# A change to a kernel

A Trainium2 kernel in raw Bass. Each change is traced through the code before it is run; then its result is given, and at the end why.

## The inputs

From the reference program:

~~~python
kernel_name = 'mk_conv_seq_d4_conv_nhwc512_r4_fe2bd6'
~~~

The reference program's inputs, by name, type and shape:

~~~text
x: float32 [8, 16, 16, 128]
L0_conv_Wq: float32 [128, 16]
L0_conv_bq: float32 [16]
L0_conv_Wk: float32 [128, 16]
L0_conv_bk: float32 [16]
L0_conv_Wv: float32 [128, 128]
L0_conv_bv: float32 [128]
L0_conv_gamma: float32 [1]
L1_conv_w1: float32 [2, 8, 16, 16]
L1_conv_b1: float32 [2, 8, 16]
L1_conv_w2: float32 [2, 8, 16, 16]
L1_conv_b2: float32 [2, 8, 16]
L2_conv_Wq: float32 [128, 16]
L2_conv_bq: float32 [16]
L2_conv_Wk: float32 [128, 16]
L2_conv_bk: float32 [16]
L2_conv_Wv: float32 [128, 128]
L2_conv_bv: float32 [128]
L2_conv_gamma: float32 [1]
L3_conv_gn_gamma: float32 [128]
L3_conv_gn_beta: float32 [128]
L3_conv_wq: float32 [128, 128]
L3_conv_bq: float32 [128]
L3_conv_wk: float32 [128, 128]
L3_conv_bk: float32 [128]
L3_conv_wv: float32 [128, 128]
L3_conv_bv: float32 [128]
L3_conv_wo: float32 [128, 128]
L3_conv_bo: float32 [128]
~~~

## The kernel

This version passes the check below. Parts that the changes do not touch are left out, as marked.

~~~python
from collections import namedtuple
from contextlib import ExitStack
import numpy as np
import concourse.bass as bass
from concourse import mybir
BATCH, HEIGHT, WIDTH, C = 8, 16, 16, 128
TOKENS = HEIGHT * WIDTH
TILE = 128
TILES = TOKENS // TILE
LAYERS = 4
MIXER, NORMED = 1, 3
CQ = C // 8
CV = C + 1
BLOCKS, BS = 8, 16
GROUPS = 32
SHRINK = 0.01
WARM_UP = 3
EPS = 1e-6
SCALE3 = 1.0 / float(np.sqrt(np.float32(C)))
FMAX = 3.0e38
ROWS = [[0, 8, 1, 2, 3, 13, 14, 15], [4, 5, 6, 7, 9, 10, 11, 12]]
XT_LOADS = [(0, 1), (1, 2), (2, 4), (4, BATCH)]
X_LOADS = [(0, 2), (2, BATCH)]
FIXED = 4
HALF = (TILE // 2 + FIXED // 2, TILE // 2)
SUMS = sum(HALF)
FREQ = 2 * SUMS
# ... lines 28 to 46 left out
    def cas(a, n):
        t = 2.0 * np.pi * ((a % n) / n)
        return np.cos(t) + np.sin(t)
# ... lines 50 to 67 left out
CONSTANTS = ["cas", "forward", "backward", "mask", "half_average"]
CONSTANT_WIDTHS = [C, FREQ, TILES * TILE, C, C]
Job = namedtuple("Job", "layer image")
JOBS = [Job(layer, image) for layer in range(LAYERS) for image in range(BATCH)]
DRAIN = 3
def job_at(slot, back):
    return JOBS[slot - back] if 0 <= slot - back < len(JOBS) else None
def attends(job):
    return job is not None and job.layer != MIXER
def mixes(job):
    return job is not None and job.layer == MIXER
def scales(job):
    return attends(job) and job.layer > MIXER
def nth(job):
    before = job.layer - (job.layer > MIXER)
    return (0 if mixes(job) else before * BATCH) + job.image + 1
PREPARED = {1: "weights2", 2: "weights3", 3: "values3", 4: "bias3",
            5: "mixer0", 6: "mixer1", 7: "mixer2", 8: "mixer3"}
WHEN = {name: k + 1 for k, name in enumerate(PREPARED.values())}
PAIR = 2
def completed_pair(job):
    if job is None or job.layer != NORMED - 1 or job.image % PAIR != PAIR - 1:
        return None
    return job.image // PAIR
SMALL_AT = {0: 0, 2: 3 * C + 1}
SMALL_WIDTH = 2 * (3 * C + 1)
COLUMNS = ["b1k", "b1n", "b2k", "b2n", "gn_gamma", "gn_beta", "bq3", "bv3",
           "gamma0", "gamma2"]
def build(nc, x_rows_d, x_t_d, ident_columns_d, constants_d, small_d, values0_d, values_d,
          blocks_d, layer3_d, out):
    fp32 = mybir.dt.float32
    ALU = mybir.AluOpType
    ACT = mybir.ActivationFunctionType
    ctx = ExitStack()
    with ctx:
        def sb(name, shape):
            return ctx.enter_context(nc.sbuf_tensor(name, shape, fp32))
        def sem(name):
            return ctx.enter_context(nc.semaphore(name))
        ident_columns = sb("ident_columns", [C, C + len(COLUMNS)])
        ident = ident_columns[:, 0:C]
        column = {n: ident_columns[:, C + k:C + k + 1] for k, n in enumerate(COLUMNS)}
        constants = sb("constants", [C, sum(CONSTANT_WIDTHS)])
        at, views = 0, {}
        for name, width in zip(CONSTANTS, CONSTANT_WIDTHS):
            views[name] = constants[:, at:at + width]
            at += width
        small = sb("small", [CQ, SMALL_WIDTH])
        values0 = sb("values0", [C, 2 * C])
        values = sb("values", [C, 3 * C])
        blocks = sb("blocks", [C, 2, 3, BS])
        layer3 = sb("layer3", [C, 4 * C + 1])
        uw = {n: sb(f"uw{n}", [C, C + 1]) for n in (0, 2, 3)}
        vw = {n: sb(f"vw{n}", [C, CV]) for n in (0, 2, 3)}
        vb = {n: sb(f"vb{n}", [C, CV]) for n in (0, 2, 3)}
        bq3_rows = sb("bq3_rows", [C, C])
# ... lines 124 to 139 left out
        negated = sb("negated", [TILE, 2, TILES, TOKENS])
        lowest = sb("lowest", [TILE, 2, TILES])
# ... lines 142 to 167 left out
        banks = ctx.enter_context(nc.psum_tensor("banks", [128, 8, 512], fp32))
        def half(job):
            return job.image % 2
        def energy_bank(job):
            return banks[:, half(job), :]
        u_bank, z_bank = banks[:, 2, 0:TOKENS], banks[:, 2, 0:FREQ]
        value_bank, w_bank = banks[:, 3, 0:TILES * CV], banks[:, 3, 0:FREQ]
        mixed_bank, g_bank = banks[:, 4, 0:TOKENS], banks[:, 4, 0:TOKENS]
        probs_t_bank, y_bank = banks[:, 5, :], banks[:, 5, 0:TOKENS]
        back_bank = banks[:, 6, 0:TOKENS]
        turned_bank = banks[:, 7, 0:TOKENS]
        prepared_bank = banks[:, 7, 0:C + 3]
        mean_bank, variance_bank = banks[:, 7, 0:PAIR], banks[:, 7, PAIR:2 * PAIR]
        ident_loaded = sem("ident_loaded")
        small_loaded = sem("small_loaded")
        values0_loaded = sem("values0_loaded")
        values_loaded = sem("values_loaded")
        blocks_loaded = sem("blocks_loaded")
# ... lines 186 to 188 left out
        x_loaded = [sem(f"x_loaded{k}") for k in range(len(X_LOADS))]
        stored = sem("stored")
        warm_up_ready = sem("warm_up_ready")
        weights0_psum = sem("weights0_psum")
        prepared_psum = sem("prepared_psum")
        weights_ready = {n: sem(f"weights_ready{n}") for n in (0, 2, 3)}
        rows3_ready = sem("rows3_ready")
        halves_made = sem("halves_made")
        diagonal_ready = sem("diagonal_ready")
        mixer_ready = sem("mixer_ready")
        pool_constants = sem("pool_constants")
        u_psum, u_ready = sem("u_psum"), sem("u_ready")
        v_psum, v_ready = sem("v_psum"), sem("v_ready")
        energy_psum, negated_ready = sem("energy_psum"), sem("negated_ready")
# ... lines 203 to 206 left out
        layer_done = {n: sem(f"layer_done{n}") for n in range(LAYERS)}
        z_psum, z_ready = sem("z_psum"), sem("z_ready")
# ... lines 209 to 213 left out
        turned_psum, turned_ready = sem("turned_psum"), sem("turned_ready")
        stats_ready, mean_sum_ready = sem("stats_ready"), sem("mean_sum_ready")
        group_mean_psum, group_mean_ready = sem("group_mean_psum"), sem("group_mean_ready")
        spread_steps, spread_ready = sem("spread_steps"), sem("spread_ready")
        variance_psum, group_var_ready = sem("variance_psum"), sem("group_var_ready")
        scale_steps, normed_ready = sem("scale_steps"), sem("normed_ready")
        def channels_first(job):
            if job.layer == 0:
                return xt_in[:, job.image, :]
            if job.layer == NORMED:
                return normed[:, job.image % 4, :]
            return stream[:, job.image, :]
        def wait_channels_first(engine, job):
            if job.layer == 0:
                engine.wait_ge(xt_loaded[[e > job.image for _, e in XT_LOADS].index(True)], 16)
            elif job.layer == NORMED:
                engine.wait_ge(normed_ready, job.image + 1)
            else:
                engine.wait_ge(layer_done[MIXER], job.image + 1)
# ... lines 233 to 235 left out
        def flat(t):
            return t.rearrange("p t k -> p (t k)")
        def halves(columns):
            return columns.rearrange("p (a b) -> p a b", a=2)
        block = ctx.enter_context(nc.Block())
        def load_xt(engine, k):
            begin, end = XT_LOADS[k]
            engine.dma_start(flat(xt_in[:, begin:end]),
                             x_t_d[:, begin * TOKENS:end * TOKENS]).then_inc(xt_loaded[k], 16)
        def load_x(engine, k):
            begin, end = X_LOADS[k]
            at = TILES * C
            engine.dma_start(rows[:, begin:end].rearrange("p b t c -> p (b t c)"),
                             x_rows_d[:, begin * at:end * at]).then_inc(x_loaded[k], 16)
        def store(engine, i, at, tokens):
            engine.dma_start(out[:, i, at:at + tokens],
                             stream[:, i, at:at + tokens]).then_inc(stored, 16)
        @block.sync
        def _(sp):
            sp.dma_start(small[:, :], small_d).then_inc(small_loaded, 16)
            for k in range(len(XT_LOADS)):
                load_xt(sp, k)
            sp.dma_start(blocks[:, :, :, :], blocks_d).then_inc(blocks_loaded, 16)
            sp.dma_start(constants[:, :], constants_d).then_inc(constants_loaded, 16)
            for i in range(BATCH - 1):
                sp.wait_ge(layer_done[NORMED], i + 1)
                store(sp, i, 0, TOKENS)
            sp.wait_ge(layer_done[NORMED], BATCH)
            store(sp, BATCH - 1, 0, TILE)
            sp.wait_ge(stored, (BATCH + 1) * 16)
# ... lines 266 to 346 left out
            def slot(now):
                ahead, back1 = job_at(now, -1), job_at(now, 1)
                spread_pair, scale_pair = (completed_pair(job_at(now, k)) for k in (5, 6))
                if spread_pair is not None:
                    channel_spreads(spread_pair)
                if scale_pair is not None:
                    norm_scales(scale_pair)
                if ahead is not None and ahead.layer == NORMED:
                    normalize(ahead)
                if scales(back1):
                    scale_probs(back1)
# ... lines 358 to 364 left out
        def _(pe):
            def small_products(b, wq_t, bk_wk_t, bq, bq_rows):
                bk, wk_t = bk_wk_t[:, 0:1], bk_wk_t[:, 1:C + 1]
                nc.tensor.matmul(b[:, 0:C + 1], wq_t, bk_wk_t, start=True, stop=True)
                nc.tensor.matmul(b[:, C + 1:C + 2], wk_t, bq, start=True, stop=True)
                return nc.tensor.matmul(b[:, C + 2:C + 3], bq_rows, bk, start=True, stop=True)
            def plain_products(n, b):
                parts = small[:, SMALL_AT[n]:SMALL_AT[n] + SMALL_WIDTH // 2]
                return small_products(b, parts[:, 0:C], parts[:, C:2 * C + 1],
                                      parts[:, 2 * C + 1:2 * C + 2], parts[:, 2 * C + 1:3 * C + 1])
            def prepare(name):
                b = prepared_bank
                wv_t, wo = layer3[:, 2 * C + 1:3 * C + 1], layer3[:, 3 * C + 1:4 * C + 1]
                cas = views["cas"]
                a2, a2_t, b2_t = diagonal[:, 0, 1], diagonal[:, 0, 2], diagonal[:, 1, 2]
                if name == "weights2":
                    pe.wait_ge(weights_ready[0], 3)
                    mm = plain_products(2, b)
                elif name == "weights3":
                    pe.wait_ge(weights_ready[2], 3)
                    pe.wait_ge(layer3_loaded, 16)
                    pe.wait_ge(ident_loaded, 16)
                    pe.wait_ge(rows3_ready, 2)
                    mm = small_products(b, layer3[:, 0:C], layer3[:, C:2 * C + 1], column["bq3"],
                                        bq3_rows[:, :])
                elif name == "values3":
                    pe.wait_ge(weights_ready[3], 3)
                    mm = nc.tensor.matmul(b[:, 0:C], wv_t, wo, start=True, stop=True)
                elif name == "bias3":
                    pe.wait_ge(weights_ready[3], 4)
                    mm = nc.tensor.matmul(b[:, 0:C], bv3_rows[:, :], wo, start=True, stop=True)
                elif name == "mixer0":
                    pe.wait_ge(diagonal_ready, 7)
                    pe.wait_ge(weights_ready[3], 5)
                    mm = nc.tensor.matmul(b[:, 0:C], cas, diagonal[:, 0, 0], start=True, stop=True)
                elif name == "mixer1":
                    pe.wait_ge(mixer_ready, 1)
                    mm = nc.tensor.matmul(b[:, 0:C], cas, diagonal[:, 1, 0], start=True, stop=True)
                elif name == "mixer2":
                    pe.wait_ge(mixer_ready, 2)
                    mm = nc.tensor.matmul(b[:, 0:C], a2_t, i_plus_b[:, :], start=True, stop=True)
                else:
                    pe.wait_ge(mixer_ready, 3)
                    nc.tensor.matmul(b[:, 0:C], b2_t, i_plus_b[:, :], start=True, stop=False)
                    nc.tensor.matmul(b[:, 0:C], ident, a2, start=False, stop=True)
                    mm = nc.tensor.matmul(b[:, C:C + 1], i_plus_b[:, :], column["b2k"],
                                          start=True, stop=True)
                mm.then_inc(prepared_psum, 1)
            def project_u(job):
                wait_channels_first(pe, job)
                if job.image == 0:
                    pe.wait_ge(weights_ready[job.layer], 1)
                if job == Job(MIXER + 1, 0):
                    pe.wait_ge(z_ready, BATCH)
                elif nth(job) > 1:
                    pe.wait_ge(u_ready, nth(job) - 1)
                nc.tensor.matmul(u_bank, uw[job.layer][:, 0:C], channels_first(job),
                                 start=True, stop=True).then_inc(u_psum, 1)
            def project_v(job):
                if job.image == 0:
                    pe.wait_ge(weights_ready[job.layer], 5)
                if job == Job(MIXER + 1, 0):
                    pe.wait_ge(first_ready, BATCH)
                elif nth(job) > 1:
                    pe.wait_ge(v_ready, nth(job) - 1)
                for tile in range(TILES):
                    mm = nc.tensor.matmul(value_bank[:, tile * CV:(tile + 1) * CV],
                                          channels_first(job)[:, tile * TILE:(tile + 1) * TILE],
                                          vw[job.layer][:, :], start=True, stop=True)
                mm.then_inc(v_psum, 1)
            def energies(job):
                pe.wait_ge(u_ready, nth(job))
                for tile in range(TILES):
                    mm = nc.tensor.matmul(
                        energy_bank(job)[:, tile * TOKENS:(tile + 1) * TOKENS],
                        u[:, half(job), tile, :], channels_first(job), start=True, stop=True)
                mm.then_inc(energy_psum, 1)
            def transpose_probs(job):
                if job == JOBS[0]:
# ... lines 444 to 482 left out
            def forward_tokens(job):
                i = job.image
                pe.wait_ge(layer_done[0], i + 1)
                if i == 0:
                    pe.wait_ge(constants_loaded, 16)
                    pe.wait_ge(u_ready, BATCH)
                sums_and_differences = halves(z_bank)
                at = 0
                for tile in range(TILES):
                    pairs = HALF[tile]
# ... lines 493 to 539 left out
            def backward_tokens(job):
# ... lines 541 to 544 left out
                for tile in range(TILES):
                    mm = nc.tensor.matmul(back_bank[:, tile * TILE:(tile + 1) * TILE],
                                          g[:, half(job), tile, :],
                                          views["backward"][:, tile * TILE:(tile + 1) * TILE],
                                          start=True, stop=True)
                mm.then_inc(back_psum, 1)
            def turn(job):
                i = job.image
                if i == 0:
                    pe.wait_ge(mixer_ready, 6)
                else:
                    pe.wait_ge(turned_ready, i)
                for tile in range(TILES):
                    mm = nc.tensor.transpose(turned_bank[:, tile * TILE:(tile + 1) * TILE],
                                             rows[:, i, tile, :], ident)
                mm.then_inc(turned_psum, 1)
            def group_means(pair):
                pe.wait_ge(mean_sum_ready, pair + 1)
                if pair > 0:
                    pe.wait_ge(group_var_ready, pair)
                nc.tensor.matmul(mean_bank, views["half_average"],
                                 mean_sum[:, pair * PAIR:(pair + 1) * PAIR],
                                 start=True, stop=True).then_inc(group_mean_psum, 1)
            def group_variances(pair):
                pe.wait_ge(spread_ready, pair + 1)
                pe.wait_ge(group_mean_ready, pair + 1)
                nc.tensor.matmul(variance_bank, views["half_average"],
                                 spread[:, pair * PAIR:(pair + 1) * PAIR],
                                 start=True, stop=True).then_inc(variance_psum, 1)
            def slot(now):
                this, back1, back2, back3, back4, back5 = (job_at(now, k) for k in range(6))
                if mixes(this):
                    forward_tokens(this)
                if attends(back1):
                    energies(back1)
                if mixes(back3):
                    backward_channels(back3)
                if mixes(back2):
                    second_product(back2)
                if attends(this):
                    project_u(this)
                if attends(back3):
                    mix_values(back3)
                if mixes(this):
                    first_product(this)
                if attends(this):
                    project_v(this)
                if mixes(back3):
                    turn(back3)
                    backward_tokens(back3)
                if attends(back2):
                    transpose_probs(back2)
                if completed_pair(back4) is not None:
                    group_means(completed_pair(back4))
                if completed_pair(back5) is not None:
                    group_variances(completed_pair(back5))
                if now in PREPARED:
                    prepare(PREPARED[now])
            pe.wait_ge(warm_up_ready, 1)
            for _ in range(WARM_UP):
                nc.tensor.matmul(banks[:, 0, 0:TOKENS], warm_up[:, 0:C], warm_up[:, :],
                                 start=True, stop=True)
            pe.wait_ge(small_loaded, 16)
            plain_products(0, prepared_bank).then_inc(weights0_psum, 1)
            for now in range(len(JOBS) + DRAIN):
                slot(now)
        @block.scalar
        def _(act):
            def move_u(job):
                act.wait_ge(u_psum, nth(job))
                nc.scalar.activation(flat(u[:, half(job)]), u_bank, ACT.Identity,
                                     bias=uw[job.layer][:, C:C + 1]).then_inc(u_ready, 1)
            def exponents(job):
                for tile in range(TILES):
                    act.wait_ge(negated_ready, (nth(job) - 1) * TILES + tile + 1)
                    if tile == 0 and nth(job) > 2:
                        act.wait_ge(inverse_ready, (nth(job) - 2) * TILES)
                    nc.scalar.activation(probs[:, half(job), tile, :], negated[:, half(job), tile, :],
                                         ACT.Exp, bias=lowest[:, half(job), tile:tile + 1],
                                         scale=-1.0,
                                         accum_out=total[:, half(job), tile:tile + 1]).then_inc(
                                             probs_ready, 1)
# ... lines 627 to 649 left out
            def slot(now):
                this, back1, back2, back3 = (job_at(now, k) for k in range(4))
                if attends(back3):
                    move_probs(back3)
                if mixes(this):
                    move_z(this)
                if mixes(back3):
                    move_g(back3)
                if attends(this):
                    move_u(this)
                if attends(back1):
                    exponents(back1)
                if mixes(back2):
                    shrink_top(back2)
                if mixes(this):
                    move_of_sums(this)
                if mixes(back3):
                    move_turned(back3)
# ... lines 668 to 671 left out
            load_x(act, 0)
            act.dma_start(values[:, :], values_d).then_inc(values_loaded, 16)
            act.dma_start(layer3[:, :], layer3_d).then_inc(layer3_loaded, 16)
            load_x(act, 1)
            for now in range(len(JOBS) + DRAIN):
                slot(now)
            act.wait_ge(layer_done[NORMED], BATCH)
            store(act, BATCH - 1, TILE, TILE)
        @block.vector
        def _(dve):
            def attention_weights(n, b):
                s = SCALE3 if n == 3 else 1.0
                nc.vector.tensor_scalar(uw[n][:, :], b[:, 1:C + 2], -s, None,
                                        ALU.mult).then_inc(weights_ready[n], 1)
                nc.vector.tensor_scalar(vw[n][:, C:CV], b[:, 0:1], s, None,
                                        ALU.mult).then_inc(weights_ready[n], 1)
                nc.vector.tensor_scalar(vb[n][:, C:CV], b[:, C + 2:C + 3], s, None,
                                        ALU.mult).then_inc(weights_ready[n], 1)
            def gated_values(n):
                loaded = values0 if n == 0 else values
                gamma = column["gamma0" if n == 0 else "gamma2"]
                dve.wait_ge(values0_loaded if n == 0 else values_loaded, 16)
                nc.vector.tensor_scalar(vw[n][:, 0:C], loaded[:, 0:C], gamma, None,
                                        ALU.mult).then_inc(weights_ready[n], 1)
                nc.vector.tensor_scalar(vb[n][:, 0:C], loaded[:, C:2 * C], gamma,
                                        None, ALU.mult).then_inc(weights_ready[n], 1)
            def take_prepared(name):
                dve.wait_ge(prepared_psum, WHEN[name])
                b = prepared_bank
                if name == "weights2":
                    attention_weights(2, b)
                elif name == "weights3":
                    attention_weights(3, b)
                elif name == "values3":
                    nc.vector.tensor_copy(vw[3][:, 0:C], b[:, 0:C]).then_inc(weights_ready[3], 1)
                elif name == "bias3":
                    dve.wait_ge(values_loaded, 16)
                    nc.vector.tensor_tensor(vb[3][:, 0:C], b[:, 0:C], values[:, 2 * C:3 * C],
                                            ALU.add).then_inc(weights_ready[3], 1)
# ... lines 711 to 715 left out
                        nc.vector.tensor_scalar(y_bias[:, k:k + 1], b[:, C:C + 1], column["b2n"],
                                                sign * SHRINK, ALU.add, ALU.add).then_inc(
                                                    mixer_ready, 1)
            def move_v(job):
                if job.image == 0:
                    dve.wait_ge(weights_ready[job.layer], 5)
                dve.wait_ge(v_psum, nth(job))
                nc.vector.tensor_tensor(
                    v[:, job.image % 4], value_bank.rearrange("p (t k) -> p t k", t=TILES),
                    vb[job.layer][:, :].unsqueeze(1).to_broadcast([TILE, TILES, CV]),
                    ALU.add).then_inc(v_ready, 1)
            def negate_energies(job):
                dve.wait_ge(v_ready, nth(job))
                dve.wait_ge(energy_psum, nth(job))
                for tile in range(TILES):
                    nc.vector.tensor_scalar(
                        negated[:, half(job), tile, :],
                        energy_bank(job)[:, tile * TOKENS:(tile + 1) * TOKENS],
                        v[:, job.image % 4, tile, C:CV], FMAX, ALU.subtract, ALU.min,
                        accum_out=lowest[:, half(job), tile:tile + 1]).then_inc(negated_ready, 1)
            def invert_total(job, tile):
                dve.wait_ge(probs_ready, (nth(job) - 1) * TILES + tile + 1)
# ... lines 738 to 763 left out
            def sum_means(pair):
                this = slice(pair * PAIR, (pair + 1) * PAIR)
                dve.wait_ge(stats_ready, (pair + 1) * PAIR)
                nc.vector.tensor_tensor(mean_sum[:, this], stats[:, this, 0, 1],
                                        stats[:, this, 1, 1], ALU.add).then_inc(mean_sum_ready, 1)
            def move_means(pair):
                dve.wait_ge(group_mean_psum, pair + 1)
                nc.vector.tensor_copy(group_mean[:, pair * PAIR:(pair + 1) * PAIR],
                                      mean_bank).then_inc(group_mean_ready, 1)
            def shifted_variance(pair):
                dve.wait_ge(variance_psum, pair + 1)
                nc.vector.tensor_scalar(group_var[:, pair * PAIR:(pair + 1) * PAIR],
                                        variance_bank, EPS, None,
                                        ALU.add).then_inc(group_var_ready, 1)
            def shrink(job):
                i = job.image
                dve.wait_ge(y_top_ready, i + 1)
                if i == 0:
                    dve.wait_ge(mixer_ready, 6)
                nc.vector.scalar_tensor_tensor(
                    y[:, half(job)], y_bank, y_bias[:, 1:2], y_top[:, half(job)], ALU.add,
                    ALU.min).then_inc(y_ready, 1)
# ... lines 786 to 808 left out
            def slot(now):
                this, back1, back2, back3 = (job_at(now, k) for k in range(4))
                moved_pair, shifted_pair = (completed_pair(job_at(now, k)) for k in (5, 6))
                if moved_pair is not None:
                    move_means(moved_pair)
                if shifted_pair is not None:
                    shifted_variance(shifted_pair)
                if attends(back1):
                    negate_energies(back1)
                if attends(back3):
                    add_residual(back3)
                if attends(back1):
                    invert_total(back1, 0)
                if mixes(back2):
                    shrink(back2)
                if attends(this):
                    move_v(this)
                if attends(back1):
                    invert_total(back1, 1)
                if mixes(this):
                    partners_results(this)
                    activate(this)
                if back3 is not None and back3.layer == NORMED - 1:
                    channel_stats(back3)
                if completed_pair(back3) is not None:
                    sum_means(completed_pair(back3))
                if mixes(back3):
                    add_turned(back3)
                if now in PREPARED:
                    take_prepared(PREPARED[now])
                if now == 2:
                    gated_values(2)
            nc.vector.memset(warm_up[:, :], 0.0).then_inc(warm_up_ready, 1)
            dve.wait_ge(weights0_psum, 1)
            attention_weights(0, prepared_bank)
            dve.wait_ge(ident_loaded, 16)
            gated_values(0)
            for now in range(len(JOBS) + DRAIN):
                slot(now)
def kernel(**inputs):
# ... lines 849 to 851 left out
    tables = {k: t.astype(np.float32) for k, t in shape_constants().items()}
    def side_by_side(parts):
        return np.ascontiguousarray(np.concatenate(parts, axis=1))
    def small(n):
        bq, bk = a[f"L{n}_conv_bq"], a[f"L{n}_conv_bk"]
        return [a[f"L{n}_conv_Wq"].T, bk[:, None], a[f"L{n}_conv_Wk"].T,
                np.broadcast_to(bq[:, None], (CQ, C))]
    def rows(bias):
        return np.broadcast_to(bias[None, :], (C, C))
    def stacked(w):
        return w.transpose(1, 2, 0, 3).reshape(C, 2, BS)
    w1, w2 = a["L1_conv_w1"], a["L1_conv_w2"]
    b1, b2 = a["L1_conv_b1"].reshape(2, C), a["L1_conv_b2"].reshape(2, C)
    cols = [b1[0], b1[1], b2[0], b2[1], a["L3_conv_gn_gamma"], a["L3_conv_gn_beta"],
            a["L3_conv_bq"], a["L3_conv_bv"],
            np.broadcast_to(a["L0_conv_gamma"], (C,)), np.broadcast_to(a["L2_conv_gamma"], (C,))]
    x = a["x"][:, np.array(ROWS)].reshape(BATCH, TILES, TILE, C)
    arrays = {
        "x_rows": np.ascontiguousarray(x.transpose(2, 0, 1, 3)).reshape(TILE, -1),
        "x_t": np.ascontiguousarray(x.transpose(3, 0, 1, 2)).reshape(C, -1),
        "ident_columns": side_by_side([tables["ident"], np.stack(cols, axis=1)]),
        "constants": side_by_side([tables[n] for n in CONSTANTS]),
        "small": side_by_side(small(0) + small(2)),
        "values0": side_by_side([a["L0_conv_Wv"], rows(a["L0_conv_bv"])]),
        "values": side_by_side([a["L2_conv_Wv"], rows(a["L2_conv_bv"]),
                                rows(a["L3_conv_bo"])]),
# ... lines 878 to 883 left out
    args = [nc.dram_tensor(f"in_{n}", t.shape, mybir.dt.float32, kind="ExternalInput").ap()
            for n, t in arrays.items()]
    out = nc.dram_tensor("out", (C, BATCH, TOKENS), mybir.dt.float32,
# ... lines 887 to 892 left out
~~~

## The check

Each version is built for the chip and then run in the instruction-level simulator with its race detector on. The run must end, and the outputs must be finite and agree with the reference within bounds. A version can fail by a data race, a semaphore race, a deadlock, NaN or inf, wrong values, a read of memory that it has not written, or a refusal by the build. The simulator fills memory that was never written with NaN and refuses most reads of bytes that still belong to an earlier tile. The race detector takes semaphore waits and drains, with what follows from them, as order. Queue order serves between TensorE's matmuls and transposes, except in the row-tile case below; on another engine it does not order a compute instruction's write after an earlier compute instruction's read, whatever the distance. It also counts as data races, when nothing orders them, two engines on one PSUM bank and 32-partition quadrant, reads included; two matmuls from different row tiles of one tiling mode into one bank and quadrant; and two Pool instructions in which different Q7 cores both read or both write the same 16 partitions, the cores being counted from each operand's start partition. A wait on an engine's compute instruction covers its earlier compute instructions. Most reads of SBUF or PSUM bytes last written under another tensor's name are refused, padding included.

## Change 1, to the kernel above

~~~diff
--- before.py
+++ after.py
@@ -81,19 +81,27 @@
 def nth(job):
     before = job.layer - (job.layer > MIXER)
     return (0 if mixes(job) else before * BATCH) + job.image + 1
-PREPARED = {1: "weights2", 2: "weights3", 3: "values3", 4: "bias3",
-            5: "mixer0", 6: "mixer1", 7: "mixer2", 8: "mixer3"}
-WHEN = {name: k + 1 for k, name in enumerate(PREPARED.values())}
+PREPARED = {1: "weights3", 2: "values3", 3: "bias3",
+            4: "mixer0", 5: "mixer1", 6: "mixer2", 7: "mixer3"}
 PAIR = 2
+MEANS_AT = 4
 def completed_pair(job):
     if job is None or job.layer != NORMED - 1 or job.image % PAIR != PAIR - 1:
         return None
     return job.image // PAIR
-SMALL_AT = {0: 0, 2: 3 * C + 1}
-SMALL_WIDTH = 2 * (3 * C + 1)
+GROUP = 32
+GROUPED = C // GROUP
 COLUMNS = ["b1k", "b1n", "b2k", "b2n", "gn_gamma", "gn_beta", "bq3", "bv3",
-           "gamma0", "gamma2"]
-def build(nc, x_rows_d, x_t_d, ident_columns_d, constants_d, small_d, values0_d, values_d,
+           "gamma0", "gamma2", "bq0", "bk0", "bq2", "bk2"]
+def sides_until(slot):
+    made = [now for now in PREPARED]
+    for pair in range(BATCH // PAIR):
+        last = (NORMED - 1) * BATCH + pair * PAIR + PAIR - 1
+        made += [last + MEANS_AT, last + MEANS_AT + 1]
+    return sum(now <= slot for now in made)
+def is_plain(job):
+    return attends(job) and job.layer != NORMED
+def build(nc, x_rows_d, x_t_d, ident_columns_d, constants_d, plain_d, values0_d, values_d,
           blocks_d, layer3_d, out):
     fp32 = mybir.dt.float32
     ALU = mybir.AluOpType
@@ -112,12 +120,12 @@
         for name, width in zip(CONSTANTS, CONSTANT_WIDTHS):
             views[name] = constants[:, at:at + width]
             at += width
-        small = sb("small", [CQ, SMALL_WIDTH])
+        plain = sb("plain", [C, 2, 2, GROUP])
         values0 = sb("values0", [C, 2 * C])
         values = sb("values", [C, 3 * C])
         blocks = sb("blocks", [C, 2, 3, BS])
         layer3 = sb("layer3", [C, 4 * C + 1])
-        uw = {n: sb(f"uw{n}", [C, C + 1]) for n in (0, 2, 3)}
+        uw = sb("uw", [C, C + 1])
         vw = {n: sb(f"vw{n}", [C, CV]) for n in (0, 2, 3)}
         vb = {n: sb(f"vb{n}", [C, CV]) for n in (0, 2, 3)}
         bq3_rows = sb("bq3_rows", [C, C])
@@ -168,18 +176,21 @@
         banks = ctx.enter_context(nc.psum_tensor("banks", [128, 8, 512], fp32))
         def half(job):
             return job.image % 2
+        QUARTER_BANKS = [0, 1, 6, 7]
         def energy_bank(job):
             return banks[:, half(job), :]
+        def energy_pair(tile):
+            at = QUARTER_BANKS[2 * tile]
+            return banks[:, at:at + 2, 0:TILE]
         u_bank, z_bank = banks[:, 2, 0:TOKENS], banks[:, 2, 0:FREQ]
+        prepared_bank = banks[:, 2, 0:C + 3]
+        mean_bank, variance_bank = banks[:, 2, 0:PAIR], banks[:, 2, PAIR:2 * PAIR]
         value_bank, w_bank = banks[:, 3, 0:TILES * CV], banks[:, 3, 0:FREQ]
         mixed_bank, g_bank = banks[:, 4, 0:TOKENS], banks[:, 4, 0:TOKENS]
         probs_t_bank, y_bank = banks[:, 5, :], banks[:, 5, 0:TOKENS]
-        back_bank = banks[:, 6, 0:TOKENS]
-        turned_bank = banks[:, 7, 0:TOKENS]
-        prepared_bank = banks[:, 7, 0:C + 3]
-        mean_bank, variance_bank = banks[:, 7, 0:PAIR], banks[:, 7, PAIR:2 * PAIR]
+        back_bank, turned_bank = banks[:, 6, 0:TOKENS], banks[:, 7, 0:TOKENS]
         ident_loaded = sem("ident_loaded")
-        small_loaded = sem("small_loaded")
+        plain_loaded = sem("plain_loaded")
         values0_loaded = sem("values0_loaded")
         values_loaded = sem("values_loaded")
         blocks_loaded = sem("blocks_loaded")
@@ -189,9 +200,9 @@
         x_loaded = [sem(f"x_loaded{k}") for k in range(len(X_LOADS))]
         stored = sem("stored")
         warm_up_ready = sem("warm_up_ready")
-        weights0_psum = sem("weights0_psum")
-        prepared_psum = sem("prepared_psum")
+        side_psum, side_taken = sem("side_psum"), sem("side_taken")
         weights_ready = {n: sem(f"weights_ready{n}") for n in (0, 2, 3)}
+        weights_parts = {0: 2, 2: 2, 3: 5}
         rows3_ready = sem("rows3_ready")
         halves_made = sem("halves_made")
         diagonal_ready = sem("diagonal_ready")
@@ -252,7 +263,7 @@
                              stream[:, i, at:at + tokens]).then_inc(stored, 16)
         @block.sync
         def _(sp):
-            sp.dma_start(small[:, :], small_d).then_inc(small_loaded, 16)
+            sp.dma_start(plain[:, :, :, :], plain_d).then_inc(plain_loaded, 16)
             for k in range(len(XT_LOADS)):
                 load_xt(sp, k)
             sp.dma_start(blocks[:, :, :, :], blocks_d).then_inc(blocks_loaded, 16)
@@ -368,72 +379,87 @@
                 nc.tensor.matmul(b[:, 0:C + 1], wq_t, bk_wk_t, start=True, stop=True)
                 nc.tensor.matmul(b[:, C + 1:C + 2], wk_t, bq, start=True, stop=True)
                 return nc.tensor.matmul(b[:, C + 2:C + 3], bq_rows, bk, start=True, stop=True)
-            def plain_products(n, b):
-                parts = small[:, SMALL_AT[n]:SMALL_AT[n] + SMALL_WIDTH // 2]
-                return small_products(b, parts[:, 0:C], parts[:, C:2 * C + 1],
-                                      parts[:, 2 * C + 1:2 * C + 2], parts[:, 2 * C + 1:3 * C + 1])
             def prepare(name):
                 b = prepared_bank
                 wv_t, wo = layer3[:, 2 * C + 1:3 * C + 1], layer3[:, 3 * C + 1:4 * C + 1]
                 cas = views["cas"]
                 a2, a2_t, b2_t = diagonal[:, 0, 1], diagonal[:, 0, 2], diagonal[:, 1, 2]
-                if name == "weights2":
-                    pe.wait_ge(weights_ready[0], 3)
-                    mm = plain_products(2, b)
-                elif name == "weights3":
-                    pe.wait_ge(weights_ready[2], 3)
+                if name == "weights3":
                     pe.wait_ge(layer3_loaded, 16)
                     pe.wait_ge(ident_loaded, 16)
                     pe.wait_ge(rows3_ready, 2)
                     mm = small_products(b, layer3[:, 0:C], layer3[:, C:2 * C + 1], column["bq3"],
                                         bq3_rows[:, :])
                 elif name == "values3":
-                    pe.wait_ge(weights_ready[3], 3)
                     mm = nc.tensor.matmul(b[:, 0:C], wv_t, wo, start=True, stop=True)
                 elif name == "bias3":
-                    pe.wait_ge(weights_ready[3], 4)
                     mm = nc.tensor.matmul(b[:, 0:C], bv3_rows[:, :], wo, start=True, stop=True)
                 elif name == "mixer0":
                     pe.wait_ge(diagonal_ready, 7)
-                    pe.wait_ge(weights_ready[3], 5)
                     mm = nc.tensor.matmul(b[:, 0:C], cas, diagonal[:, 0, 0], start=True, stop=True)
                 elif name == "mixer1":
-                    pe.wait_ge(mixer_ready, 1)
                     mm = nc.tensor.matmul(b[:, 0:C], cas, diagonal[:, 1, 0], start=True, stop=True)
                 elif name == "mixer2":
-                    pe.wait_ge(mixer_ready, 2)
                     mm = nc.tensor.matmul(b[:, 0:C], a2_t, i_plus_b[:, :], start=True, stop=True)
                 else:
-                    pe.wait_ge(mixer_ready, 3)
                     nc.tensor.matmul(b[:, 0:C], b2_t, i_plus_b[:, :], start=True, stop=False)
                     nc.tensor.matmul(b[:, 0:C], ident, a2, start=False, stop=True)
                     mm = nc.tensor.matmul(b[:, C:C + 1], i_plus_b[:, :], column["b2k"],
                                           start=True, stop=True)
-                mm.then_inc(prepared_psum, 1)
-            def project_u(job):
+                mm.then_inc(side_psum, 1)
+            def project_u(job, now):
                 wait_channels_first(pe, job)
-                if job.image == 0:
-                    pe.wait_ge(weights_ready[job.layer], 1)
                 if job == Job(MIXER + 1, 0):
                     pe.wait_ge(z_ready, BATCH)
                 elif nth(job) > 1:
                     pe.wait_ge(u_ready, nth(job) - 1)
-                nc.tensor.matmul(u_bank, uw[job.layer][:, 0:C], channels_first(job),
-                                 start=True, stop=True).then_inc(u_psum, 1)
+                if sides_until(now - 1):
+                    pe.wait_ge(side_taken, sides_until(now - 1))
+                source = channels_first(job)
+                if is_plain(job):
+                    for which in range(2):
+                        for group in range(GROUPED):
+                            tile = group % TILES if which else group // TILES
+                            at = group * GROUP
+                            mm = nc.tensor.matmul(
+                                u_bank[at:at + GROUP, which * TILE:(which + 1) * TILE],
+                                plain[:, job.layer // 2, which],
+                                source[:, tile * TILE:(tile + 1) * TILE], start=True, stop=True)
+                else:
+                    if job.image == 0:
+                        pe.wait_ge(weights_ready[job.layer], 1)
+                    mm = nc.tensor.matmul(u_bank, uw[:, 0:C], source, start=True, stop=True)
+                mm.then_inc(u_psum, 1)
             def project_v(job):
                 if job.image == 0:
-                    pe.wait_ge(weights_ready[job.layer], 5)
+                    pe.wait_ge(weights_ready[job.layer], weights_parts[job.layer])
                 if job == Job(MIXER + 1, 0):
                     pe.wait_ge(first_ready, BATCH)
                 elif nth(job) > 1:
                     pe.wait_ge(v_ready, nth(job) - 1)
-                for tile in range(TILES):
-                    mm = nc.tensor.matmul(value_bank[:, tile * CV:(tile + 1) * CV],
+                width = CV if job.layer == NORMED else C
+                for tile in range(TILES):
+                    mm = nc.tensor.matmul(value_bank[:, tile * CV:tile * CV + width],
                                           channels_first(job)[:, tile * TILE:(tile + 1) * TILE],
-                                          vw[job.layer][:, :], start=True, stop=True)
+                                          vw[job.layer][:, 0:width], start=True, stop=True)
                 mm.then_inc(v_psum, 1)
             def energies(job):
                 pe.wait_ge(u_ready, nth(job))
+                if is_plain(job):
+                    if job.layer == MIXER + 1 and job.image < DRAIN:
+                        pe.wait_ge(layer_done[MIXER], BATCH - 2 + job.image)
+                        pe.wait_ge(turned_ready, BATCH - 2 + job.image)
+                    if nth(job) > 1:
+                        pe.wait_ge(negated_ready, (nth(job) - 1) * TILES)
+                    for group in range(GROUPED):
+                        own = slice(group * GROUP, group * GROUP + CQ)
+                        mm = nc.tensor.matmul(banks[:, QUARTER_BANKS[group], 0:TILE],
+                                              u[own, half(job), 0, :], u[own, half(job), 1, :],
+                                              start=True, stop=True)
+                    mm.then_inc(energy_psum, 1)
+                    return
+                if job.image == 0:
+                    pe.wait_ge(negated_ready, (nth(job) - 1) * TILES)
                 for tile in range(TILES):
                     mm = nc.tensor.matmul(
                         energy_bank(job)[:, tile * TOKENS:(tile + 1) * TOKENS],
@@ -552,25 +578,26 @@
                 i = job.image
                 if i == 0:
                     pe.wait_ge(mixer_ready, 6)
+                    pe.wait_ge(negated_ready, BATCH * TILES)
                 else:
                     pe.wait_ge(turned_ready, i)
+                    pe.wait_ge(layer_done[MIXER], i)
+                if i >= BATCH - 2:
+                    pe.wait_ge(negated_ready, nth(Job(MIXER + 1, i - (BATCH - 2))) * TILES)
                 for tile in range(TILES):
                     mm = nc.tensor.transpose(turned_bank[:, tile * TILE:(tile + 1) * TILE],
                                              rows[:, i, tile, :], ident)
                 mm.then_inc(turned_psum, 1)
             def group_means(pair):
                 pe.wait_ge(mean_sum_ready, pair + 1)
-                if pair > 0:
-                    pe.wait_ge(group_var_ready, pair)
                 nc.tensor.matmul(mean_bank, views["half_average"],
                                  mean_sum[:, pair * PAIR:(pair + 1) * PAIR],
-                                 start=True, stop=True).then_inc(group_mean_psum, 1)
+                                 start=True, stop=True).then_inc(side_psum, 1)
             def group_variances(pair):
                 pe.wait_ge(spread_ready, pair + 1)
-                pe.wait_ge(group_mean_ready, pair + 1)
                 nc.tensor.matmul(variance_bank, views["half_average"],
                                  spread[:, pair * PAIR:(pair + 1) * PAIR],
-                                 start=True, stop=True).then_inc(variance_psum, 1)
+                                 start=True, stop=True).then_inc(side_psum, 1)
             def slot(now):
                 this, back1, back2, back3, back4, back5 = (job_at(now, k) for k in range(6))
                 if mixes(this):
@@ -582,7 +609,7 @@
                 if mixes(back2):
                     second_product(back2)
                 if attends(this):
-                    project_u(this)
+                    project_u(this, now)
                 if attends(back3):
                     mix_values(back3)
                 if mixes(this):
@@ -594,6 +621,8 @@
                     backward_tokens(back3)
                 if attends(back2):
                     transpose_probs(back2)
+                if sides_until(now) > sides_until(now - 1):
+                    pe.wait_ge(u_ready, nth(this))
                 if completed_pair(back4) is not None:
                     group_means(completed_pair(back4))
                 if completed_pair(back5) is not None:
@@ -604,16 +633,22 @@
             for _ in range(WARM_UP):
                 nc.tensor.matmul(banks[:, 0, 0:TOKENS], warm_up[:, 0:C], warm_up[:, :],
                                  start=True, stop=True)
-            pe.wait_ge(small_loaded, 16)
-            plain_products(0, prepared_bank).then_inc(weights0_psum, 1)
+            pe.wait_ge(plain_loaded, 16)
             for now in range(len(JOBS) + DRAIN):
                 slot(now)
         @block.scalar
         def _(act):
             def move_u(job):
                 act.wait_ge(u_psum, nth(job))
-                nc.scalar.activation(flat(u[:, half(job)]), u_bank, ACT.Identity,
-                                     bias=uw[job.layer][:, C:C + 1]).then_inc(u_ready, 1)
+                if is_plain(job):
+                    for which, name in enumerate(("bq", "bk")):
+                        move = nc.scalar.activation(
+                            u[:, half(job), which], u_bank[:, which * TILE:(which + 1) * TILE],
+                            ACT.Identity, bias=column[f"{name}{job.layer}"])
+                else:
+                    move = nc.scalar.activation(flat(u[:, half(job)]), u_bank, ACT.Identity,
+                                                bias=uw[:, C:C + 1])
+                move.then_inc(u_ready, 1)
             def exponents(job):
                 for tile in range(TILES):
                     act.wait_ge(negated_ready, (nth(job) - 1) * TILES + tile + 1)
@@ -673,20 +708,20 @@
             act.dma_start(values[:, :], values_d).then_inc(values_loaded, 16)
             act.dma_start(layer3[:, :], layer3_d).then_inc(layer3_loaded, 16)
             load_x(act, 1)
+            act.wait_ge(ident_loaded, 16)
             for now in range(len(JOBS) + DRAIN):
                 slot(now)
             act.wait_ge(layer_done[NORMED], BATCH)
             store(act, BATCH - 1, TILE, TILE)
         @block.vector
         def _(dve):
-            def attention_weights(n, b):
-                s = SCALE3 if n == 3 else 1.0
-                nc.vector.tensor_scalar(uw[n][:, :], b[:, 1:C + 2], -s, None,
-                                        ALU.mult).then_inc(weights_ready[n], 1)
-                nc.vector.tensor_scalar(vw[n][:, C:CV], b[:, 0:1], s, None,
-                                        ALU.mult).then_inc(weights_ready[n], 1)
-                nc.vector.tensor_scalar(vb[n][:, C:CV], b[:, C + 2:C + 3], s, None,
-                                        ALU.mult).then_inc(weights_ready[n], 1)
+            def attention_weights(b):
+                nc.vector.tensor_scalar(uw[:, :], b[:, 1:C + 2], -SCALE3, None,
+                                        ALU.mult).then_inc(weights_ready[3], 1)
+                nc.vector.tensor_scalar(vw[3][:, C:CV], b[:, 0:1], SCALE3, None,
+                                        ALU.mult).then_inc(weights_ready[3], 1)
+                nc.vector.tensor_scalar(vb[3][:, C:CV], b[:, C + 2:C + 3], SCALE3, None,
+                                        ALU.mult).then_inc(weights_ready[3], 1)
             def gated_values(n):
                 loaded = values0 if n == 0 else values
                 gamma = column["gamma0" if n == 0 else "gamma2"]
@@ -696,12 +731,10 @@
                 nc.vector.tensor_scalar(vb[n][:, 0:C], loaded[:, C:2 * C], gamma,
                                         None, ALU.mult).then_inc(weights_ready[n], 1)
             def take_prepared(name):
-                dve.wait_ge(prepared_psum, WHEN[name])
+                dve.wait_ge(side_psum, list(PREPARED.values()).index(name) + 1)
                 b = prepared_bank
-                if name == "weights2":
-                    attention_weights(2, b)
-                elif name == "weights3":
-                    attention_weights(3, b)
+                if name == "weights3":
+                    attention_weights(b)
                 elif name == "values3":
                     nc.vector.tensor_copy(vw[3][:, 0:C], b[:, 0:C]).then_inc(weights_ready[3], 1)
                 elif name == "bias3":
@@ -716,18 +749,33 @@
                         nc.vector.tensor_scalar(y_bias[:, k:k + 1], b[:, C:C + 1], column["b2n"],
                                                 sign * SHRINK, ALU.add, ALU.add).then_inc(
                                                     mixer_ready, 1)
+                made = {"weights3": (weights_ready[3], 3), "values3": (weights_ready[3], 4),
+                        "bias3": (weights_ready[3], 5), "mixer3": (mixer_ready, 6)}
+                ready, count = made.get(name, (mixer_ready, int(name[-1]) + 1))
+                dve.wait_ge(ready, count)
+                nc.vector.sem_inc(side_taken, 1)
             def move_v(job):
                 if job.image == 0:
-                    dve.wait_ge(weights_ready[job.layer], 5)
+                    dve.wait_ge(weights_ready[job.layer], weights_parts[job.layer])
                 dve.wait_ge(v_psum, nth(job))
+                width = CV if job.layer == NORMED else C
                 nc.vector.tensor_tensor(
-                    v[:, job.image % 4], value_bank.rearrange("p (t k) -> p t k", t=TILES),
-                    vb[job.layer][:, :].unsqueeze(1).to_broadcast([TILE, TILES, CV]),
+                    v[:, job.image % 4, :, 0:width],
+                    value_bank.rearrange("p (t k) -> p t k", t=TILES)[:, :, 0:width],
+                    vb[job.layer][:, 0:width].unsqueeze(1).to_broadcast([TILE, TILES, width]),
                     ALU.add).then_inc(v_ready, 1)
             def negate_energies(job):
-                dve.wait_ge(v_ready, nth(job))
+                if job.layer == NORMED:
+                    dve.wait_ge(v_ready, nth(job))
                 dve.wait_ge(energy_psum, nth(job))
                 for tile in range(TILES):
+                    if is_plain(job):
+                        nc.vector.tensor_scalar(
+                            negated[:, half(job), tile, :].rearrange("p (t k) -> p t k", t=TILES),
+                            energy_pair(tile), -1.0, FMAX, ALU.mult, ALU.min,
+                            accum_out=lowest[:, half(job), tile:tile + 1]).then_inc(
+                                negated_ready, 1)
+                        continue
                     nc.vector.tensor_scalar(
                         negated[:, half(job), tile, :],
                         energy_bank(job)[:, tile * TOKENS:(tile + 1) * TOKENS],
@@ -767,14 +815,18 @@
                 nc.vector.tensor_tensor(mean_sum[:, this], stats[:, this, 0, 1],
                                         stats[:, this, 1, 1], ALU.add).then_inc(mean_sum_ready, 1)
             def move_means(pair):
-                dve.wait_ge(group_mean_psum, pair + 1)
+                dve.wait_ge(side_psum, len(PREPARED) + 2 * pair + 1)
                 nc.vector.tensor_copy(group_mean[:, pair * PAIR:(pair + 1) * PAIR],
                                       mean_bank).then_inc(group_mean_ready, 1)
+                dve.wait_ge(group_mean_ready, pair + 1)
+                nc.vector.sem_inc(side_taken, 1)
             def shifted_variance(pair):
-                dve.wait_ge(variance_psum, pair + 1)
+                dve.wait_ge(side_psum, len(PREPARED) + 2 * pair + 2)
                 nc.vector.tensor_scalar(group_var[:, pair * PAIR:(pair + 1) * PAIR],
                                         variance_bank, EPS, None,
                                         ALU.add).then_inc(group_var_ready, 1)
+                dve.wait_ge(group_var_ready, pair + 1)
+                nc.vector.sem_inc(side_taken, 1)
             def shrink(job):
                 i = job.image
                 dve.wait_ge(y_top_ready, i + 1)
@@ -839,8 +891,6 @@
                 if now == 2:
                     gated_values(2)
             nc.vector.memset(warm_up[:, :], 0.0).then_inc(warm_up_ready, 1)
-            dve.wait_ge(weights0_psum, 1)
-            attention_weights(0, prepared_bank)
             dve.wait_ge(ident_loaded, 16)
             gated_values(0)
             for now in range(len(JOBS) + DRAIN):
@@ -852,10 +902,8 @@
     tables = {k: t.astype(np.float32) for k, t in shape_constants().items()}
     def side_by_side(parts):
         return np.ascontiguousarray(np.concatenate(parts, axis=1))
-    def small(n):
-        bq, bk = a[f"L{n}_conv_bq"], a[f"L{n}_conv_bk"]
-        return [a[f"L{n}_conv_Wq"].T, bk[:, None], a[f"L{n}_conv_Wk"].T,
-                np.broadcast_to(bq[:, None], (CQ, C))]
+    def grouped(bias):
+        return np.tile(np.pad(bias, (0, GROUP - CQ)), GROUPED)
     def rows(bias):
         return np.broadcast_to(bias[None, :], (C, C))
     def stacked(w):
@@ -864,14 +912,18 @@
     b1, b2 = a["L1_conv_b1"].reshape(2, C), a["L1_conv_b2"].reshape(2, C)
     cols = [b1[0], b1[1], b2[0], b2[1], a["L3_conv_gn_gamma"], a["L3_conv_gn_beta"],
             a["L3_conv_bq"], a["L3_conv_bv"],
-            np.broadcast_to(a["L0_conv_gamma"], (C,)), np.broadcast_to(a["L2_conv_gamma"], (C,))]
+            np.broadcast_to(a["L0_conv_gamma"], (C,)), np.broadcast_to(a["L2_conv_gamma"], (C,)),
+            grouped(a["L0_conv_bq"]), grouped(a["L0_conv_bk"]), grouped(a["L2_conv_bq"]),
+            grouped(a["L2_conv_bk"])]
+    plain = np.stack([np.stack([a[f"L{n}_conv_{w}"] for w in ("Wq", "Wk")], axis=1)
+                      for n in (0, 2)], axis=1)
     x = a["x"][:, np.array(ROWS)].reshape(BATCH, TILES, TILE, C)
     arrays = {
         "x_rows": np.ascontiguousarray(x.transpose(2, 0, 1, 3)).reshape(TILE, -1),
         "x_t": np.ascontiguousarray(x.transpose(3, 0, 1, 2)).reshape(C, -1),
         "ident_columns": side_by_side([tables["ident"], np.stack(cols, axis=1)]),
         "constants": side_by_side([tables[n] for n in CONSTANTS]),
-        "small": side_by_side(small(0) + small(2)),
+        "plain": np.ascontiguousarray(np.pad(plain, ((0, 0), (0, 0), (0, 0), (0, GROUP - CQ)))),
         "values0": side_by_side([a["L0_conv_Wv"], rows(a["L0_conv_bv"])]),
         "values": side_by_side([a["L2_conv_Wv"], rows(a["L2_conv_bv"]),
                                 rows(a["L3_conv_bo"])]),
~~~

### Trace

1. The diff, in order.
- Constants: PREPARED loses weights2 and moves to slots 1 to 7. MEANS_AT, GROUP=32 and GROUPED=4 are new, COLUMNS grows from 10 to 14, and `sides_until` and `is_plain` are new.
- SBUF: `small` becomes `plain` [128,2,2,32], and `uw` becomes one tensor.
- PSUM: `prepared_bank`, `mean_bank` and `variance_bank` move from bank 7 to bank 2. Quarter banks 0, 1, 6, 7 hold plain energies.
- Semaphores: `side_psum` and `side_taken` replace `weights0_psum` and `prepared_psum`, and also serve the group statistics. `weights_parts` is new.
- SP: loads `plain`.
- PE: `prepare` drops chain waits. `project_u`, `project_v`, `energies`, `turn`, the group matmuls and `slot` change.
- ACT: `move_u` does two activations for plain jobs, and `ident_loaded` is waited for.
- DVE: weights, `take_prepared`, `move_v`, `negate_energies` and the statistics moves change.
- Host: `grouped` and `plain` arrays.

2. Host data. Each stack over Wq, Wk is [128,2,16]. The outer stack gives [128,2,2,16], padded to 32. `plain[:, job.layer // 2, which]` picks 0 for layer 0 and 1 for layer 2. `cols` has 8+2+4=14 entries in the order of COLUMNS. Lanes 16 to 31 of each group get zero weights and zero bias. `plain` is waited for before the slots, and ACT waits for `ident_loaded`. Closed.

3. `project_u`, job 0. Four groups times two matmuls use K=128 and M=32, into `u_bank[at:at + GROUP, ...]`, starts 0, 32, 64, 96. q takes token tile group//2 and k takes group%2. These are column tiles in one row tile, in distinct quadrants, with widths 0:128 and 128:256. Legal operands; the full 256 columns are filled before ACT reads.

4. `energies`, plain. Row tiles start at 0, 32, 64, 96 with K=16, M=128, N=128, each into its own bank 0, 1, 6, 7. Could row tiles of one mode collide in a bank? Group g always goes to the same bank, so no. The warm-up writes to bank 0 are covered by `pe.wait_ge(u_ready, nth(job))`, since `u_psum` follows them. Reuse is covered by `negated_ready >= (nth-1)*2`: 0 extra for job 0, 14 for nth 8, 30 for nth 16.

5. Values. Partitions are query tokens, as in the old form, where Wq Wk^T was applied to the queries. `energy_pair(0)` is banks 0,1 and `energy_pair(1)` is banks 6,7, key tiles 0 and 1. Multiplying by -1 and taking the minimum with FMAX gives -energy and its minimum, which `exponents` undoes with scale -1. A three-dimensional PSUM read with one tensor input is legal for VectorE. `v[..., C:CV]` is unwritten for plain jobs and the printed readers skip it; `mix_values` is left out.

6. Banks 6 and 7 in the mixer. `turn` image 0 (slot 11) waits for negated_ready 16, reached in DVE slot 8. Layer 2 energies images 0, 1, 2 (slots 17, 18, 19) wait for turned and layer_done of 6, 7, 8. `turn` images 0 to 5 precede slot 17, image 6 is in slot 17 after energies, and image 7 in slot 18, so no cycle. `turn` image 6 waits for nth 9 times 2 = 18, made by DVE at the head of slot 17. Image 7 waits for 20 in slot 18. These close.

7. Weight counts. Layers 0 and 2 get two increments from `gated_values`, and `weights_parts` says 2. Layer 3 gets 3+1+1=5. `take_prepared` waits on 3, 4, 5, then mixer 1, 2, 3, 6, before `sem_inc`; part of its mixer branch is left out. The old waits for `mixer_ready` 3 and 6 agree with those counts.

8. Bank 2, side product after u. In slots 1 to 7 and 21 to 28, `this` attends, so `pe.wait_ge(u_ready, nth(this))` puts ACT's read of `u_bank` before the side matmul. `move_u(this)` does not wait on anything later in PE's slot, so this does not block.

9. Bank 2, u after side product. In slot 2 `project_u` waits side_taken 1, in slot 7 it waits 6. In slot 22 it waits 8: `move_means` leads DVE slot 22. In slot 29 it waits 15, met by `shifted_variance` at the head of DVE slot 29. Side numbers of pair 0 are 8 and 9, of pair 3 14 and 15, matching `len(PREPARED) + 2 * pair + 1` and `+ 2`. Closed wherever the next slot runs `project_u`.

10. What follows the last prepared product? PREPARED ends with `7: "mixer3"`. PE slot 7 ends with matmuls into `b[:, 0:C]` and `b[:, C:C + 1]` of bank 2, raising side_psum to 7. JOBS[8] is Job(1, 0), a mixer job, so slot 8 has no `project_u`, and nothing there waits for side_taken 7. Slot 8 opens with `forward_tokens`, whose target is `halves(z_bank)`, with `z_bank` = `banks[:, 2, 0:FREQ]`, all 128 partitions and overlapping columns.

11. Do its waits cover DVE's read in `take_prepared("mixer3")`? The printed ones are `layer_done[0] >= 1`, `constants_loaded >= 16` and `u_ready >= BATCH`. The first concerns image 0, finished around slot 3. The third is ACT's `move_u` for image 7, which the side matmul already waited for in slot 7, before mixer3 was even computed. Neither follows DVE's read, which comes after side_psum 7 at the end of DVE slot 7.

12. Could the left-out rest of `forward_tokens` hold the order? It is unchanged. In the version before, mixer3 was computed at the end of PE slot 8, after this function, so a wait there for the mixer3 result would have deadlocked. The old function needed no guard, because the product was in bank 7. The next `project_u` wait that includes side 7 is in slot 16. In-order PE protects its two writes from each other, but not DVE's read from PE's overwrite.

13. The Trainium skill's PSUM page says a TensorE write and a VectorE read on the same bank and quadrant at once collide, and that accesses must be guarded by bank and quadrant. Here even the addresses overlap, so i.e. the read of the mixer3 product and its bias column stands unordered against the z matmuls.

14. Remaining places. The statistics run in slots 21 to 28, where the next slot attends, so step 9 holds. `move_v` drops column C for plain jobs and restores it for layer 3, whose negation still waits `v_ready`. `uw` is written in slot 1 and first read in layer 3. No other fault appears in the printed lines.

15. Weighing. The one fault found is the missing order at the slot 7 to slot 8 boundary, independent of schedule for a detector based on waits. Wrong values could follow from the same overwrite, but the unordered pair of accesses is met first. The forecast is a data race on PSUM bank 2.

Verdict before the run: it fails with a data race (chance of passing: 6 in 100).

### Result

The version failed with a data race.

~~~text
PsumBankConflict: PSUM bank conflict (core 0): DVE READ(banks) and the earlier PE WRITE(banks) both use PSUM bank 2, partitions 0-31, and nothing orders them: the earlier instruction is PE instruction #168 and engine DVE is only synchronized with PE instructions through #166.
Prior Instruction I-509 :  PE Matmult out=[dt.float32@banks_set+1090:[[4096, 128], [130, 2], [1, 64]]] in=[dt.float32@constants_set+260:[[900, 128], [1, 128]], dt.float32@rows_set+128:[[2048, 128], [1, 128]]] start_tensor_calc=True stop_tensor_calc=True tile_size=(128, 128) tile_position=(0, 0)  update:S[z_psum]++1
Current Instruction I-1659 : DVE TensorCopy wait:S[side_psum]>=7 out=[dt.float32@mixer_set+384:[[512, 128], [1, 128]]] in=[dt.float32@banks_set+1024:[[4096, 128], [1, 128]]]  update:S[mixer_ready]++1
~~~

## Trying a fix

Steps 10 and 11 found this. PE instruction #168, updating z_psum, is the `forward_tokens` write; DVE I-1659, waiting side_psum>=7, is the mixer3 read, both on bank 2. The repair puts side_taken 7 before the first z write, where `project_u`'s wait is absent.

~~~diff
--- before.py
+++ after.py
@@ -513,4 +513,5 @@
                     pe.wait_ge(constants_loaded, 16)
                     pe.wait_ge(u_ready, BATCH)
+                    pe.wait_ge(side_taken, len(PREPARED))
                 sums_and_differences = halves(z_bank)
                 at = 0
~~~

`take_prepared` raises side_taken to 7 only after mixer_ready reaches 6, so both the copy and the bias-column reads precede the first z matmul. In the printed lines DVE slot 7 needs nothing from PE slot 8, so no cycle is expected. Statistics begin in slot 21 and cannot supply the count early. The remaining risk is a hidden second fault in left-out code, such as a reader of v's dropped column or a bank 6 or 7 use; that keeps the chance below certainty. Chance of passing: 79 in 100.

The patched version passed the check.

The pass confirms that `side_taken` 7 orders the z writes behind DVE's reads, with no deadlock; the patched version was not run on a chip. The patch cures the fault and keeps the change whole. The semaphore need not be `side_taken`: by the printed counts, a wait for `mixer_ready` 6 at the same place would also follow DVE's reads of the mixer3 product (not run). It gives up an overlap: image 0's forward matmuls can no longer run while DVE takes mixer3. Later z writes follow the same wait in PE's program order, and the printed lines show no other place to mend.

## Why change 1 failed

The PSUM page of the Trainium skill gives the rule: two engines' accesses to one bank and quadrant need an order. A chip is exposed too: by that page a collision can return wrong reads, and here the product can also be overwritten (not run). Before the change, the product lay in bank 7, whose next user, `turn`, waited for `mixer_ready` 6.

The trace in hindsight. The forecast was right, by the real cause. Steps 10 to 12 decided it: no `project_u` in slot 8, printed waits that do not follow the DVE read, and a sound argument about the left-out rest of `forward_tokens`. Recounted and holding: side numbers 8, 9, 14 and 15, statistics slots 21 to 28, `turn` waits of 18 and 20, and slot 16 as the next `project_u` that includes side 7. The patched version, with one added wait, settles for the simulator the doubts closed in steps 4, 6 and 9. Step 5 left `mix_values` unseen, and the pass supports its reading that the unwritten column C does no harm.

To carry over. When a scratch product moves into a PSUM bank shared with other phases, list every next user of that bank, the first job of a different phase included. Check that each is ordered after what other engines did before it in the same bank and quadrants, by its own wait or by an earlier one that implies it.
